# A change to a kernel

A Trainium2 kernel in Tile. Each change is traced through the code before it is run; then its result is given, and at the end why.

## The inputs

From the reference program:

~~~python
kernel_name = 'mk_gnn_preln_d1_gnn_r8_08bc4e'
_drawn_inputs = setup_inputs
def setup_inputs(seed: int=0):
    np.random.seed(seed)
    _w = jnp.asarray
    def _rec_inputs():
        import jax
        import jax.numpy as jnp
        _gk = jax.random.key(seed)
        x = -0.0003713 + 1 * jax.random.normal(jax.random.fold_in(_gk, 1), (12500, 128), jnp.float32)
        _s = jax.random.randint(jax.random.fold_in(_gk, 2), (200000,), 0, 12500, jnp.int32)
        _d = jax.random.randint(jax.random.fold_in(_gk, 3), (200000,), 0, 12500, jnp.int32)
        _loop = jnp.arange(12500, dtype=jnp.int32)
        src = jnp.concatenate([_s, _d, _loop])
        dst = jnp.concatenate([_d, _s, _loop])
        _o = jnp.argsort(dst, stable=True)
        src = src[_o]
        dst = dst[_o]
        edge_attr_48 = -4.21973e-05 + 0.999841 * jax.random.normal(jax.random.fold_in(_gk, 12), (412500, 48), jnp.float32)
        return (x, src, dst, edge_attr_48)
    x, src, dst, edge_attr_48 = _rec_inputs()
    def _L0_gnn_setup():
        import jax, jax.numpy as jnp
        import numpy as np
        N_NODES = 12500
        N_EDGES = 200000
        NODE_DIM = 128
        EDGE_DIM = 48
        GLOBAL_DIM = 64
        N_GRAPHS = 64
        HIDDEN = 256
        key = jax.random.key(seed)
        ks = jax.random.split(key, 9)
        nodes = jax.random.normal(ks[0], (N_NODES, NODE_DIM), dtype=jnp.float32)
        edges = jax.random.normal(ks[1], (N_EDGES, EDGE_DIM), dtype=jnp.float32)
        edge_index = jax.random.randint(ks[2], (2, N_EDGES), 0, N_NODES, dtype=jnp.int64)
        batch = jnp.sort(jax.random.randint(ks[3], (N_NODES,), 0, N_GRAPHS, dtype=jnp.int64))
        graph_globals = jax.random.normal(ks[4], (N_GRAPHS, GLOBAL_DIM), dtype=jnp.float32)
        in_dim = NODE_DIM + EDGE_DIM + GLOBAL_DIM
        s1 = 1.0 / np.sqrt(in_dim)
        s2 = 1.0 / np.sqrt(HIDDEN)
        W1 = jax.random.uniform(ks[5], (in_dim, HIDDEN), minval=-s1, maxval=s1, dtype=jnp.float32)
        b1 = jax.random.uniform(ks[6], (HIDDEN,), minval=-s1, maxval=s1, dtype=jnp.float32)
        W2 = jax.random.uniform(ks[7], (HIDDEN, NODE_DIM), minval=-s2, maxval=s2, dtype=jnp.float32)
        b2 = jax.random.uniform(ks[8], (NODE_DIM,), minval=-s2, maxval=s2, dtype=jnp.float32)
        return {'nodes': nodes, 'edges': edges, 'edge_index': edge_index, 'batch': batch, 'graph_globals': graph_globals, 'W1': W1, 'b1': b1, 'W2': W2, 'b2': b2}
    _L0_gnn_all = _L0_gnn_setup()
    _L0_gnn_in = {k: v for k, v in _L0_gnn_all.items() if k in ('graph_globals', 'W1', 'b1', 'W2', 'b2')}
    del _L0_gnn_all
    return {'x': x, 'src': src, 'dst': dst, 'edge_attr_48': edge_attr_48, 'L0_gnn_graph_globals': _L0_gnn_in['graph_globals'], 'L0_gnn_W1': _L0_gnn_in['W1'], 'L0_gnn_b1': _L0_gnn_in['b1'], 'L0_gnn_W2': _L0_gnn_in['W2'], 'L0_gnn_b2': _L0_gnn_in['b2']}
def setup_inputs(seed=0):
    import zlib
    import numpy as np
    out = dict(_drawn_inputs(seed))
    spreads = {}
    factors = {'L0_gnn_b1': 4.149}
    for name, (base, spread) in spreads.items():
        noise = np.random.default_rng([zlib.crc32(name.encode()), seed]).standard_normal(out[name].shape)
        drawn = base * np.exp(spread * noise) if base else spread * noise
        out[name] = jnp.asarray(drawn.astype(out[name].dtype))
    for name, factor in factors.items():
        out[name] = (out[name] * factor).astype(out[name].dtype)
    return out
~~~

## The kernel

This version passes the check below. Parts that the changes do not touch are left out, as marked.

~~~python
from contextlib import ExitStack
from itertools import groupby
import concourse.bass as bass
import concourse.tile as tile
from concourse import mybir
from concourse.bass import ds
from concourse._compat import with_exitstack
from concourse.masks import make_identity
F32 = mybir.dt.float32
I32 = mybir.dt.int32
AF = mybir.ActivationFunctionType
OP = mybir.AluOpType
AX = mybir.AxisListType
ET = mybir.EngineType
PSUM = bass.MemoryType.PSUM
P = 128
EPS = 1e-5
T = 6
CE = P * T
CG = 4
GE = CG * CE
GI = 11
IE = GI * GE
IN = 1024
BN = 512
R = 4
RZ = 2
DF = 3
GSTEP = 93
BACK = 46
WIN = 186
V = 28
ROW = 320
LEAD = 24
NV = 32
SLOTS = [(1, 6), (2, 7), (3, 8), (4, 9), (5,), (10, 11)]
NS = len(SLOTS)
HI = 64
def pieces(g):
    a = GSTEP * g - BACK if g < GI else IN - BACK
    out = []
    for bank, lo, hi in ((0, 0, BN), (1, BN, 2 * BN), (0, 2 * BN, 3 * BN)):
        s, e = max(a, lo), min(a + WIN, hi)
        if s < e:
            out.append((bank, s - lo, s - a, e - s))
    return out
class Flow:
    def __init__(self, nc, tc):
        self.nc, self.tc = nc, tc
        self.of = {"PE": nc.tensor, "ACT": nc.scalar, "DVE": nc.vector, "POOL": nc.gpsimd, "SP": nc.sync}
        self.seq = []
        self.at = None
    def op(self, eng, name, reads, writes, emit, dma=False, late=None):
        self.seq.append(dict(eng=eng, name=name, r=tuple(reads), w=tuple(writes), emit=emit, dma=dma, it=self.at, late=late or {}))
    def chain(self, eng, name, reads, writes, *fns):
        for n, fn in enumerate(fns):
            self.op(eng, f"{name}.{n}", reads, writes, lambda i, fn=fn: [fn()])
    def order(self, loop):
# ... lines 59 to 62 left out
        self.body, self.ahead = {}, {e: {} for e in self.of}
# ... lines 64 to 71 left out
        before = None
        for o in self.seq:
            e, known = o["eng"], knows[o["eng"]]
            def learn(d):
                for k, v in d["knew"].items():
                    known[k] = max(known.get(k, -1), v)
                known[domain(d)] = max(known.get(domain(d), -1), d["n"])
# ... lines 79 to 113 left out
        waited = {d["name"] for o in self.seq for d in o["waits"]}
        waited |= {n for w in self.body.values() for n, _ in w} | {n for w in self.ahead.values() for n in w}
        made, self.sem, self.rank = {}, {}, {}
        for o in self.seq:
# ... lines 118 to 121 left out
            if key not in made:
                made[key] = [self.tc.alloc_semaphore(key.replace(".", "_")), 0]
# ... lines 124 to 128 left out
        for w in self.body.values():
            for n, back in w:
                self.extra[n] = max(self.extra[n], 1 - (self.at_lo[n] - back))
    def at_name(self, name, it):
        if not hasattr(self, "index"):
            self.index = {}
        if len(self.index) == 0:
            for o in self.seq:
                self.index.setdefault((o["name"], o["it"]), []).append(o)
        return [o for o in self.index.get((name, it), []) if "knew" in o]
    def unit(self, name):
        return 16 if self.first[name]["dma"] else 1
    def prepare(self, eng):
        for n, k in sorted(self.extra.items()):
            if k and self.first[n]["eng"] == eng:
                self.of[eng].sem_inc(self.sem[n], k * self.unit(n))
    def emit(self, o, waits, i):
        eng = self.of[o["eng"]]
# ... lines 147 to 157 left out
    def value(self, d):
        return (self.rank[d["name"], d["count"]] + self.extra[d["name"]]) * self.unit(d["name"])
    def straight(self, some):
        for o in some:
            self.emit(o, [(d["name"], self.sem[d["name"]], self.value(d)) for d in o["waits"]], o["it"])
    def run(self):
        lo, hi = self.loop
# ... lines 165 to 170 left out
        self.straight([o for o in start if o["eng"] != "PE"])
        regs = {}
        for o in body:
            for n, back in self.body.get(o["name"], []):
                u = self.unit(n)
                key = (o["eng"], u, (self.at_lo[n] - lo - back + self.extra[n]) * u)
                if key not in regs:
                    r = self.of[o["eng"]].alloc_register(f"w_{o['eng']}_{len(regs)}")
                    self.of[o["eng"]].reg_mov(r, key[2] + lo * u)
                    regs[key] = r
        def ahead(e):
            for n, c in sorted(self.ahead[e].items()):
                self.of[e].wait_ge(self.sem[n], (self.rank[n, c] + self.extra[n]) * self.unit(n))
        def repeat(o, i):
            waits = []
            for n, back in self.body.get(o["name"], []):
                u = self.unit(n)
                waits.append((n, self.sem[n], regs[(o["eng"], u, (self.at_lo[n] - lo - back + self.extra[n]) * u)]))
            self.emit(o, waits, i)
        def count(e):
            for (f, u, _), r in regs.items():
                if e == f:
                    self.of[e].reg_add(r, r, u)
        others = [e for e in self.of if e != "PE"]
        for e in others:
            ahead(e)
        every = {o["name"] for o in self.seq if o["it"] == hi}
        with nc.Fori(lo, hi + 1, 1, engines=[self.of[e].engine for e in others]) as i:
            for e in others:
                mine = [o for o in body if o["eng"] == e]
                for always, some in groupby(mine, lambda o: o["name"] in every):
                    with ExitStack() as last:
                        if not always:
                            last.enter_context(self.of[e].If(i < hi))
                        for o in some:
                            repeat(o, i)
            for e in others:
                count(e)
        own = [o for o in body if o["eng"] == "PE"]
        cut = [o["name"] for o in own].index(self.mark)
        with nc.Fori(0, hi - lo + 2, 1, engines=[nc.tensor.engine]) as j:
            with nc.tensor.If(j > 0):
                for o in own[cut:]:
                    repeat(o, None)
                count("PE")
            with nc.tensor.If(j < 1):
                self.straight([o for o in start if o["eng"] == "PE"])
                ahead("PE")
            with nc.tensor.If(j < hi - lo + 1):
                for brief, some in groupby(own[:cut], lambda o: o["name"] in self.brief):
                    some = list(some)
                    if not brief:
                        for o in some:
                            repeat(o, None)
                        continue
                    with nc.tensor.If(j > 0):
                        for o in some:
                            repeat(o, None)
                    with nc.tensor.Else():
                        for o in some:
                            repeat(dict(o, emit=self.brief[o["name"]]), None)
        self.straight(end)
def general(tc, x, dst, edge_attr, graph_globals, W1, b1, W2, b2, out):
    nc = tc.nc
    N, D = x.shape
    E, DE = edge_attr.shape
    G = graph_globals.shape[1]
    H = W1.shape[1]
    NCH = -(-E // CE)
    NFULL = E // CE
    TAIL = E - NFULL * CE
    TP = TAIL // T
    NB = -(-NCH // P)
    NH = H // P
    WA = 64
    with tc.tile_pool(name="any", bufs=1) as ap, tc.tile_pool(name="ps_any", bufs=1, space=PSUM) as pp:
        ident = ap.tile([P, P], F32, name="g_ident")
        make_identity(nc, ident)
        iota = ap.tile([P, WA], F32, name="g_iota")
        nc.gpsimd.iota(iota, pattern=[[1, WA]], base=0, channel_multiplier=0, allow_small_or_imprecise_dtypes=True)
        eps = ap.tile([P, 1], F32, name="g_eps")
        nc.vector.memset(eps, EPS)
        aggT = ap.tile([DE, N + WA], F32, name="g_agg")
        nc.vector.memset(aggT, 0.0)
        rel = ap.tile([P, NCH, T], F32, name="g_rel")
        lo_row = ap.tile([1, NB * P], I32, name="g_lo")
        hi_row = ap.tile([1, NB * P], I32, name="g_hi")
        for b in range(NB):
            rows = min(P, NCH - b * P)
            full = min(P, NFULL - b * P)
            di = ap.tile([P, CE], I32, name="g_di")
# ... lines 262 to 269 left out
            df = ap.tile([P, CE], F32, name="g_df")
            nc.vector.tensor_copy(df[:rows], di[:rows])
            sp = ap.tile([P, 2], F32, name="g_sp")
# ... lines 273 to 276 left out
            for s, row in ((0, lo_row), (1, hi_row)):
                pr = pp.tile([1, P], F32, name="g_pr")
# ... lines 279 to 281 left out
            for t in range(T):
                pt = pp.tile([P, P], F32, name="g_pt")
                nc.tensor.transpose(pt[:, :rows], dv[:rows, t, :], ident[:rows, :rows])
                nc.scalar.copy(rel[:, b * P:b * P + rows, t], pt[:, :rows])
        def windows(ev, rv, c):
# ... lines 287 to 289 left out
            r = ap.tile([P, T], F32, name="g_r")
            nc.vector.tensor_scalar(r, rv, float(WA), None, OP.add)
            with tc.For_i(lo, hi + 1, WA) as at:
                at = nc.s_assert_within(at, 0, N - 1, skip_runtime_bounds_check_because="at most hi")
                nc.vector.tensor_scalar(r, r, float(-WA), None, OP.add)
                oh = ap.tile([P, T, WA], F32, name="g_oh")
                nc.vector.tensor_tensor(oh, iota[:, None, :].to_broadcast([P, T, WA]),
                                        r[:, :, None].to_broadcast([P, T, WA]), OP.is_equal)
                ps = pp.tile([DE, WA], F32, name="g_ps")
# ... lines 299 to 301 left out
        with tc.For_i(0, NFULL, 1) as c:
            e = ap.tile([P, T * DE], F32, name="g_e")
            nc.sync.dma_start(e, edge_attr[ds(c * CE, CE)].rearrange("(p t) d -> p (t d)", t=T))
            windows(e, rel[:, ds(c, 1), :].rearrange("p c t -> p (c t)"), ds(c, 1))
        if TAIL:
            e = ap.tile([P, T * DE], F32, name="g_e")
# ... lines 308 to 310 left out
        w1h = ap.tile([D, H], F32, name="g_w1h")
        w1a = ap.tile([DE, H], F32, name="g_w1a")
        w1u = ap.tile([G, H], F32, name="g_w1u")
        w2 = ap.tile([P, NH, D], F32, name="g_w2")
        b1_sb = ap.tile([P, NH], F32, name="g_b1")
        u = ap.tile([G, 1], F32, name="g_u")
        b2_sb = ap.tile([P, D], F32, name="g_b2")
        bias = ap.tile([P, NH], F32, name="g_bias")
# ... lines 319 to 326 left out
        pb = pp.tile([P, NH], F32, name="g_pb")
# ... lines 328 to 330 left out
        def rows_of(v, a, m):
            return (v[a:a + m] if isinstance(a, int) else v[ds(a, m)])
        def mlp(a, m):
            xt = ap.tile([P, D], F32, name="g_x")
            nc.sync.dma_start(xt[:m], rows_of(x, a, m))
            st = ap.tile([P, 6], F32, name="g_st")
            mv = ap.tile([P, 2], F32, name="g_mv")
            nc.vector.bn_stats(st[:m], xt[:m])
            nc.vector.bn_aggr(mv[:m], st[:m])
            sc = ap.tile([P, 1], F32, name="g_sc")
            sh = ap.tile([P, 1], F32, name="g_sh")
# ... lines 342 to 344 left out
            xn = ap.tile([P, D], F32, name="g_xn")
            nc.scalar.activation(xn[:m], xt[:m], AF.Relu, bias=sh[:m], scale=sc[:m])
            pt = pp.tile([P, P], F32, name="g_pt")
            nc.tensor.transpose(pt[:, :m], xn[:m], ident[:m, :m])
            hT = ap.tile([P, P], F32, name="g_hT")
            nc.scalar.copy(hT[:, :m], pt[:, :m])
            ag = ap.tile([DE, P], F32, name="g_ag")
            av = aggT[:, a:a + m] if isinstance(a, int) else aggT[:, ds(a, m)]
            nc.vector.tensor_scalar(ag[:, :m], av, 0.0, None, OP.add)
            hid = ap.tile([P, NH, P], F32, name="g_hid")
            for k in range(NH):
                ph = pp.tile([P, P], F32, name="g_ph")
# ... lines 357 to 359 left out
            po = pp.tile([P, D], F32, name="g_po")
            for k in range(NH):
                nc.tensor.matmul(po[:m], hid[:, k, :m], w2[:, k], start=(k == 0), stop=(k == NH - 1))
            ot = ap.tile([P, D], F32, name="g_ot")
# ... lines 364 to 384 left out
):
    nc = tc.nc
    N, D = x.shape
    E, DE = edge_attr.shape
    G = graph_globals.shape[1]
    H = W1.shape[1]
    NH = H // P
    NIT = E // IE
    NCH = -(-E // CE)
    NFULL = E // CE
    TAIL = E - NFULL * CE
    TP = TAIL // T
    NG = -(-NCH // CG)
    NB = -(-NCH // P)
    RC = NCH - (NIT * GI + 1) * CG
    RN = N - NIT * IN
# ... lines 401 to 403 left out
    flag = ctx.enter_context(tc.tile_pool(name="flag", bufs=1))
    bad = flag.tile([1, 1], I32)
    sbufs = ExitStack()
    const = sbufs.enter_context(tc.tile_pool(name="const", bufs=1))
    psum = sbufs.enter_context(tc.tile_pool(name="psum", bufs=1, space=PSUM))
    def bank(name):
        return psum.tile([P, BN], F32, name=name)
    S = [bank("s0"), bank("s1")]
    agg = [bank("ax"), bank("ay")]
    pt = bank("pt")
    ph = [bank("ph0"), bank("ph1")]
    po = bank("po")
    lead = const.tile([P, LEAD], F32)
    wide = [const.tile([P, len(p) * CG, ROW], F32, name=f"e{s}") for s, p in enumerate(SLOTS)]
    e = [w[:, :, :T * DE] for w in wide]
    rel = const.tile([P, T, ((NIT + 1) * GI + 1) * CG], F32)
    off = const.tile([P, (NIT + 1) * GI + 1], F32)
    worst = const.tile([P, 3], F32)
    far = const.tile([P, 1], F32)
    farm = const.tile([P, 1], F32)
    rel_i = const.tile([P, GI, q], F32)
    off_i = const.tile([P, GI], F32)
    oh = [const.tile([P, len(p) * q, V], F32, name=f"oh{s}") for s, p in enumerate(SLOTS)]
    pl = [const.tile([P, len(p), WIN], F32, name=f"pl{s}") for s, p in enumerate(SLOTS[:-1])]
# ... lines 428 to 430 left out
    pln = const.tile([P, WIN], F32)
    plf = const.tile([P, WIN], F32)
    ssf = const.tile([P, 2, DE], F32)
    ss = [const.tile([P, len(p), DE], F32, name=f"ss{s}") for s, p in enumerate(SLOTS)]
    two = (("a", R), ("b", R), ("r", RZ))
    RR = [r for _, r in two]
    xt = [const.tile([P, r, D], F32, name=f"x{k}") for k, r in two]
    xb = [const.tile([P, r, D], F32, name=f"xb{k}") for k, r in two]
    xn = [const.tile([P, r, D], F32, name=f"xn{k}") for k, r in two]
    hT = [const.tile([P, r, P], F32, name=f"ht{k}") for k, r in two]
    ag = [const.tile([P, r, P], F32, name=f"ag{k}") for k, r in (("s", R), ("r", RZ))]
    hid = [const.tile([P, NH, r, P], F32, name=f"hid{k}") for k, r in two]
    ot = [const.tile([P, r, D], F32, name=f"ot{k}") for k, r in two]
    st = [const.tile([P, r, 6], F32, name=f"st{k}") for k, r in two]
    sm = [const.tile([P, 4, r], F32, name=f"sm{k}") for k, r in two]
    sc = [const.tile([P, r], F32, name=f"sc{k}") for k, r in two]
    sh = [const.tile([P, r], F32, name=f"sh{k}") for k, r in two]
    hold = [const.tile([P, max(NIT - 1, n) * R * D], F32, name=f"hold{k}") for k, n in (("a", -(-(NB + DF) * CE // (R * D))), ("b", 0))]
    ssr = const.tile([P, 2, DE], F32)
    w1h = const.tile([D, H], F32)
    w1a = const.tile([P, H], F32)
    w1u = const.tile([G, H], F32)
    w2 = const.tile([P, NH, D], F32)
    b1_sb = const.tile([P, NH], F32)
    u = const.tile([G, 1], F32)
    b2_sb = const.tile([P, D], F32)
    bias = const.tile([P, NH], F32)
    ident = const.tile([P, P], F32)
    iota_v = const.tile([P, V], F32)
    iota_w = const.tile([P, WIN], F32)
    eps = const.tile([P, 1], F32)
    zero = const.tile([P, 1], F32)
    base = const.tile([P, NIT + 1, GI], F32)
    nmod_i = const.tile([P, 1], I32)
    nmod = const.tile([P, 1], F32)
    m4 = const.tile([P, P // CG], F32)
    a4 = const.tile([P, CG], F32)
    aq = const.tile([P, CG, NV], F32)
    di = [hold[0][:, b * CE:(b + 1) * CE].bitcast(I32) for b in range(NB)]
    df = [hold[0][:, (NB + k) * CE:(NB + k + 1) * CE] for k in range(DF)]
    fc = [const.tile([P, 1], F32, name=f"fc{k}") for k in range(NB)]
    mf = [const.tile([P, P // CG], F32, name=f"mf{k}") for k in range(NB)]
    vv = const.tile([P, NB * P // CG], F32)
    wcol = const.tile([P, 1], F32)
    wmax = const.tile([1, 1], F32)
    f = Flow(nc, tc)
    op = f.op
    A, B, Z = 0, 1, 2
    def dma(eng, name, reads, writes, dst_ap, src_ap):
        def emit(i):
            with nc.allow_non_contiguous_dma(reason="small pieces"):
                return [f.of[eng].dma_start(dst_ap(i) if callable(dst_ap) else dst_ap, src_ap(i) if callable(src_ap) else src_ap)]
        op(eng, name, reads, writes, emit, dma=True)
    def load_dst(b):
        rows = min(P, NCH - b * P)
        full = min(P, NFULL - b * P)
        d = di[b]
        k = f"di{b}"
        dma("SP", f"ld{b}", [], [k], d[:full], dst[b * P * CE:(b * P + full) * CE].rearrange("(c e) -> c e", e=CE))
        if full < rows:
            n = CE // TAIL
            dma("SP", f"ld{b}r", [], [k + "r"], d[full:rows, :n * TAIL].rearrange("a (n e) -> a n e", e=TAIL),
                dst[None, None, E - TAIL:E].to_broadcast([1, n, TAIL]))
            dma("SP", f"ld{b}s", [], [k + "s"], d[full:rows, n * TAIL:], dst[None, E - TAIL:E - TAIL + CE - n * TAIL])
    def span(ap, i, a, n):
        return ap[ds(a(i), n)] if not isinstance(i, int) else ap[a(i):a(i) + n]
    def load_e(s, j, only=None):
        for k, g in enumerate(SLOTS[s]):
            if only not in (None, k):
                continue
            dma("SP", f"le{s}.{k}", [], [f"e{s}.{k}"], e[s][:, k * CG:(k + 1) * CG],
                lambda i, g=g: span(edge_attr, i, lambda i: (i + j) % NIT * IE + g * GE, GE).rearrange("(c p t) d -> p c (t d)", p=P, t=T))
    FULL = NFULL - (NIT * GI + 1) * CG
    def load_rest():
        at = (NIT * GI + 1) * GE
        dma("SP", "lez", [], ["e0.0", "e0.1"], e[0][:, :FULL], edge_attr[at:at + FULL * CE].rearrange("(c p t) d -> p c (t d)", p=P, t=T))
        dma("SP", "lezt", [], ["e0.1", "ezt"], e[0][:TP, FULL], edge_attr[E - TAIL:E].rearrange("(p t) d -> p (t d)", t=T))
    def rows_of(ap, i, a, m, r):
        return span(ap, i, a, m * r).rearrange("(p r) d -> p (r d)", r=r)
    def load_x(k, a, m=P, eng="ACT"):
        r = RR[k]
        dv = xt[k].rearrange("p r d -> p (r d)")
        q = m - m % 16
        dma(eng, f"lx{k}", [], [f"x{k}"], dv[:q], lambda i: rows_of(x, i, a, q, r))
        if q < m:
            dma(eng, f"lx{k}t", [], [f"x{k}t"], dv[q:m], lambda i: rows_of(x, i, lambda i: a(i) + q * r, m - q, r))
    def store(k, a, m=P, eng="SP"):
        r = RR[k]
        dv = ot[k].rearrange("p r d -> p (r d)")
        q = m - m % 16
        dma(eng, f"so{k}", [f"ot{k}"], [], lambda i: rows_of(out, i, a, q, r), dv[:q])
        if q < m:
            dma(eng, f"so{k}t", [f"ot{k}"], [], lambda i: rows_of(out, i, lambda i: a(i) + q * r, m - q, r), dv[q:m])
    flat = base.rearrange("p i g -> p (i g)")
    def dst_shape(b):
        rows = min(P, NCH - b * P)
        return rows, min(P // CG, NG - b * P // CG), b * P // CG
    def dst_1(b):
        rows, n, g0 = dst_shape(b)
        d = di[b]
        k = f"di{b}"
        src = [k] + ([k + "r", k + "s"] if b == NB - 1 else [])
        op("DVE", f"fc{b}", src, [f"fc{b}"], lambda i: [nc.vector.tensor_copy(fc[b][:rows], d[:rows, 0:1])])
        k = b % DF
        op("DVE", f"df{b}", src + [f"fc{b}"], [f"df{k}"], lambda i: [
            nc.vector.tensor_scalar(df[k][:rows], d[:rows], fc[b][:rows], (V - 1) / 2, OP.subtract, OP.subtract)])
        op("DVE", f"mf{b}", [f"fc{b}", "m4"], [f"mf{b}"], lambda i: [nc.vector.tensor_scalar(mf[b][:rows], m4[:rows], fc[b][:rows], None, OP.mult)])
    def dst_2(b):
# ... lines 539 to 544 left out
        for t0 in range(0, T, 3):
# ... lines 546 to 549 left out
            op("ACT", f"cd{b}.{t0}", [key], [f"rel{b}.{t0}"], lambda i, t0=t0, pv=pv: [nc.scalar.copy(rv[:, t0:t0 + 3], pv[:, :, :rows])])
    def dst_3(bk, key, some):
        g0 = some[0] * (P // CG)
        n = min(NG, (some[-1] + 1) * (P // CG)) - g0
        vs = [f"vv{b}" for b in some]
        op("DVE", f"vv{some[0]}", [key, "base"], vs, lambda i: [
            nc.vector.tensor_tensor(vv[:, g0:g0 + n], bk[:, g0:g0 + n], flat[:, g0:g0 + n], OP.subtract)])
        op("DVE", f"of{some[0]}x", vs + ["nmod"], [f"off{b}" for b in some], lambda i: [
            nc.vector.tensor_scalar(off[:, g0:g0 + n], vv[:, g0:g0 + n], nmod, (WIN - V) / 2, OP.add, OP.add)])
    def farthest():
        op("DVE", "fa", ["rel_i"], ["far"], lambda i: [nc.vector.tensor_reduce(
            far, rel_i.rearrange("p g t -> p (g t)"), AX.X, OP.max, apply_absolute_value=True)])
        op("DVE", "fm", ["far"], ["farm"], lambda i: [nc.vector.tensor_tensor(farm, farm, far, OP.max)])
    def verdict_0():
        v0 = NG - 1
        live = NV * (NCH - v0 * CG)
        vs = [f"vv{b}" for b in range(NB)]
        op("DVE", "w0", vs, ["worst1"], lambda i: [nc.vector.tensor_reduce(worst[:, 0:1], vv[:, :v0], AX.X, OP.max, apply_absolute_value=True)])
        op("DVE", "w1", vs, ["worst2"], lambda i: [nc.vector.tensor_reduce(worst[:live, 1:2], vv[:live, v0:NG], AX.X, OP.max, apply_absolute_value=True)])
        f.chain("DVE", "w2", ["worst1", "worst2"], ["worst"],
            lambda: nc.vector.tensor_reduce(worst[:, 2:3], worst[:, 0:2], AX.X, OP.max),
            lambda: nc.vector.tensor_scalar(worst[:, 2:3], worst[:, 2:3], -(WIN - V) / 2, None, OP.add))
    def verdict_1():
        farthest()
        f.chain("DVE", "wc", ["worst", "farm"], ["wcol"],
            lambda: nc.vector.tensor_scalar(wcol, farm, -(V - 1) / 2, None, OP.add),
            lambda: nc.vector.tensor_tensor(wcol, wcol, worst[:, 2:3], OP.max))
    def verdict_2():
        op("PE", "wt", ["wcol", "ident"], ["S1"], lambda i: [nc.tensor.transpose(S[1][:1, 3 * P:], wcol, ident)])
        f.chain("DVE", "wm", ["S1"], ["wmax", "bad"],
            lambda: nc.vector.tensor_reduce(wmax, S[1][:1, 3 * P:], AX.X, OP.max),
            lambda: nc.vector.tensor_scalar(bad, wmax, 0.0, 1.0, OP.max, OP.min))
    def cols(ap, i, a, n):
        return ap[:, ds(a(i), n)] if not isinstance(i, int) else ap[:, a(i):a(i) + n]
    def fetch(j):
        it = (f.at or 0) + j
        g0, g1 = it * GI + 1, min(NG, (it + 1) * GI + 1)
        m = GI * CG
        blocks = [b for b in range(NB) if b * P < g1 * CG and (b + 1) * P > g0 * CG]
        rv = rel_i.rearrange("p g (c t) -> p (g c) t", t=T)
        at = lambda i: ((i + j) * GI + 1) * CG
        op("DVE", "fr", ["relz"] + [f"rel{b}.{t0}" for b in blocks for t0 in (0, 3)], ["rel_i"], lambda i: [nc.vector.tensor_scalar(
            rv, (rel[:, :, at(i):at(i) + m] if isinstance(i, int) else rel[:, :, ds(at(i), m)]).rearrange("p t c -> p c t"),
            0.0, None, OP.add)])
    def fetch_off(j):
        it = (f.at or 0) + j
        g0, g1 = it * GI + 1, min(NG, (it + 1) * GI + 1)
        blocks = [b for b in range(NB) if b * P < g1 * CG and (b + 1) * P > g0 * CG]
        op("DVE", "fo", ["offz"] + [f"off{b}" for b in blocks], ["off_i"], lambda i: [nc.vector.tensor_scalar(
            off_i, cols(off, i, lambda i: (i + j) * GI + 1, GI), 0.0, None, OP.add)])
    def onehot(name, o, reads, r):
        k, n = r.shape[1], r.shape[2]
        ov = o.rearrange("p (k n) v -> p k n v", k=k)
        op("DVE", f"oh{name}", reads + ["iota_v"], [f"oh{name}"], lambda i: [nc.vector.tensor_tensor(
            ov, iota_v[:, None, None, :].to_broadcast([P, k, n, V]), r[:, :, :, None].to_broadcast([P, k, n, V]), OP.is_equal)])
    def windows(name, out, reads, o):
        op("DVE", f"pl{name}", reads + ["iota_w"], [f"pl{name}"], lambda i: [
            nc.vector.tensor_scalar(out[:, j], iota_w, o[j], None, OP.is_equal) for j in range(len(o))])
    def onehots(s):
        g = SLOTS[s]
        onehot(s, oh[s], ["rel_i"], rel_i[:, g[0] - 1:g[0]] if len(g) == 1 else rel_i[:, g[0] - 1:g[1]:g[1] - g[0]])
    def split(name, o, some, reads, value):
        emits, c = [], 0
        for j, frm, w, _, _ in some:
            emits.append((c, j, frm, w))
            c += w
        op("DVE", name, reads + ["iota_w"], [name], lambda i: [
            nc.vector.tensor_scalar(o[:, c:c + w], iota_w[:, frm:frm + w], value(j), None, OP.is_equal) for c, j, frm, w in emits])
    def places_near():
        split("pln", pln, near, ["off_i"], lambda j: off_i[:, SLOTS[-1][j] - 1:SLOTS[-1][j]])
    def places_far():
        split("plf", plf, far_, ["off_i"], lambda j: off_i[:, SLOTS[-1][j] - 1:SLOTS[-1][j]])
    def place_ends(sides):
        todo = []
        for side in sides:
            sv, pv, some = ((ss[5], pln, near), (ssf, plf, far_))[side]
            c = 0
            for j, frm, w, bk, at in some:
                todo.append((-w, side, sv[:, j], pv[:, c:c + w], bk, at, w))
                c += w
        todo.sort(key=lambda v: (v[0], 1 - v[1]))
        fresh = sides == (1,)
        op("PE", "pc5" + "f" * fresh, [v for side in sides for v in (("ss5", "pln"), ("ssf", "plf"))[side]],
           [f"bk{b}" for b in sorted({v[4] for v in todo})], lambda i: [
            nc.tensor.matmul(agg[bk][HI * bk:HI * bk + DE, at:at + w], sv, pv, start=fresh and n == 0, stop=True, skip_group_check=True)
            for n, (_, _, sv, pv, bk, at, w) in enumerate(todo)], late={"ss5": 1} if 0 in sides else None)
    def keep_ends():
        op("ACT", "ssf", ["ss5"], ["ssf"], lambda i: [nc.scalar.copy(ssf, ss[5])])
    def places(s):
        windows(s, pl[s], ["off_i"], [off_i[:, v - 1:v] for v in SLOTS[s]])
    def add_up(name, k, o, ev, sv, reads, n):
        m = -(-n // CG)
        op("PE", f"su{name}", [f"oh{name}"] + reads, [f"S{k}"], lambda i: [
            nc.tensor.matmul(
                S[k][NV * c:NV * c + V, j * DE:(j + 1) * DE], o[:, (j * CG + c) * T + t], ev[:, j * CG + c, t * DE:(t + 1) * DE],
                start=(t == 0), stop=(t == T - 1), skip_group_check=True)
            for j in range(m) for t in range(T) for c in range(min(CG, n - j * CG))], late={f"le{name}.1": CG * T})
        op("ACT", f"ss{name}", [f"S{k}"], [f"ss{name}"], lambda i: [nc.scalar.copy(sv.rearrange("p j d -> p (j d)"), S[k][:, :m * DE])])
    def sums(s):
        m = len(SLOTS[s])
        add_up(s, s % 2, oh[s], e[s], ss[s], [f"e{s}.{j}" for j in range(m)], m * CG)
    def place(s, fresh=(), part=None):
        groups, sv, pv = SLOTS[s], ss[s], pl[s]
        todo = [(n, j) + v for j, g in enumerate(groups) for n, v in enumerate(pieces(g)) if part is None or v[0] == part]
        todo.sort(key=lambda v: v[2] if len(groups) == 1 else (v[0] if v[1] == 0 else 1 - v[0], v[1]))
        seen = set()
        def emit(i):
            seen.clear()
            out = []
            for _, j, bk, at, frm, w in todo:
                h = HI * bk
                out.append(nc.tensor.matmul(agg[bk][h:h + DE, at:at + w], sv[:, j], pv[:, j, frm:frm + w],
                                            start=bk in fresh and bk not in seen, stop=True, skip_group_check=True))
                seen.add(bk)
            return out
        op("PE", f"pc{s}" + ("" if part is None else f".{part}"), [f"ss{s}", f"pl{s}"], [f"bk{b}" for b in sorted({v[2] for v in todo})], emit)
    def stats(k, m=P):
        op("DVE", f"st{k}", [f"x{k}", f"x{k}t"], [f"st{k}"], lambda i: [nc.vector.bn_stats(st[k][:m, r], xt[k][:m, r]) for r in range(RR[k])])
    def variance(k, m=P):
        s = sm[k][:m]
        op("DVE", f"sm{k}.0", [f"st{k}"], [f"sm{k}a"], lambda i: [
            nc.vector.tensor_tensor(s[:, 0:2], st[k][:m, :, 1:3].rearrange("p r c -> p c r"), st[k][:m, :, 4:6].rearrange("p r c -> p c r"), OP.add)])
        op("DVE", f"sm{k}.1", [f"st{k}"], [f"sm{k}b"], lambda i: [
            nc.vector.tensor_tensor(s[:, 2], st[k][:m, :, 1], st[k][:m, :, 4], OP.subtract)])
        f.chain("DVE", f"sm{k}.2", [f"sm{k}a"], [f"sm{k}b"],
            lambda: nc.vector.tensor_tensor(s[:, 2], s[:, 2], s[:, 2], OP.mult),
            lambda: nc.vector.scalar_tensor_tensor(s[:, 3], s[:, 2], D / 4.0, s[:, 1], OP.mult, OP.add))
        op("ACT", f"sq{k}", [f"sm{k}b", "eps"], [f"sc{k}"], lambda i: [nc.scalar.activation(sc[k][:m], s[:, 3], AF.Sqrt, bias=eps[:m], scale=1.0 / D)])
    def shift(k, m=P):
        s = sm[k][:m]
        f.chain("DVE", f"sh{k}", [f"sm{k}a"], [f"sc{k}", f"sh{k}"],
            lambda: nc.vector.reciprocal(sc[k][:m], sc[k][:m]),
            lambda: nc.vector.scalar_tensor_tensor(sh[k][:m], s[:, 0], -0.5, sc[k][:m], OP.mult, OP.mult))
    def norm(k, m=P):
        op("ACT", f"xn{k}", [f"x{k}", f"x{k}t", f"sc{k}", f"sh{k}"], [f"xn{k}"], lambda i: [
            nc.scalar.activation(xn[k][:m, r], xt[k][:m, r], AF.Relu, bias=sh[k][:m, r:r + 1], scale=sc[k][:m, r:r + 1]) for r in range(RR[k])])
    def add_b(k, m=P, eng="DVE"):
        op(eng, f"xb{k}", [f"x{k}", f"x{k}t", "b2"], [f"xb{k}"], lambda i: [
            f.of[eng].tensor_tensor(xb[k][:m], xt[k][:m], b2_sb[:m, None, :].to_broadcast([m, RR[k], D]), OP.add)])
    def turn(k, m=P, bk=None, key="PT", eng="ACT"):
        pv = (pt if bk is None else bk)[:, :RR[k] * P].rearrange("p (r c) -> p r c", r=RR[k])
        copy = nc.scalar.copy if eng == "ACT" else nc.vector.tensor_copy
        op("PE", f"tu{k}", [f"xn{k}", "ident"], [key], lambda i: [nc.tensor.transpose(pv[:, r, :m], xn[k][:m, r], ident[:m, :m]) for r in range(RR[k])])
        op(eng, f"hT{k}", [key], [f"hT{k}"], lambda i: [copy(hT[k][:, :, :m], pv[:, :, :m])])
    def sums_out(k, m=P):
        h, r = HI * (k % 2), RR[k]
        op("ACT", f"ag{k}", [f"bk{k % 2}"], [f"ag{k}"], lambda i: [
            nc.scalar.copy(ag[k // 2][h:h + DE, :, :m], agg[k % 2][h:h + DE, :m * r].rearrange("p (c r) -> p r c", r=r))])
    def layer_x(name, key, o, k, a, first=True, m=P):
        op("PE", f"hh{name}", [f"hT{k}", "w1h"], [key], lambda i: [
            nc.tensor.matmul(o, w1h[:, a * P:(a + 1) * P], hT[k][:, :, :m], start=first, stop=False, skip_group_check=True)])
    def layer_e(name, key, o, k, a, m=P):
        h = HI * (k % 2)
        op("PE", f"ha{name}", [f"ag{k}", "w1a", "w1b"], [key], lambda i: [
            nc.tensor.matmul(o, w1a[h:h + DE, a * P:(a + 1) * P], ag[k // 2][h:h + DE, :, :m], start=False, stop=True, skip_group_check=True)])
    def relu(name, key, o, k, a, m=P, eng="ACT"):
        if eng == "ACT":
            op("ACT", f"hi{name}", [key, "bias"], [f"hid{k}.{a}"], lambda i: [
                nc.scalar.activation(hid[k][:, a, :, :m], o, AF.Relu, bias=bias[:, a:a + 1])])
        else:
            op("DVE", f"hi{name}", [key, "bias"], [f"hid{k}.{a}"], lambda i: [
                nc.vector.tensor_scalar(hid[k][:, a, :, :m], o, bias[:, a:a + 1], 0.0, OP.add, OP.max)])
    middle = [(a, k) + v for a, bs in enumerate(((("PH0", ph[0]), ("PH1", ph[1])), (("PT", pt), ("PO", po)))) for k, v in enumerate(bs)]
    def layers(fn):
        for a, k, key, bk in middle:
            fn(f"{k}.{a}", key, bk.rearrange("p (r c) -> p r c", r=R), k, a)
    def second(k, m=P, bk=None, key="PO", keep=None):
        ov = (po if bk is None else bk)[:, :RR[k] * D].rearrange("p (r d) -> p r d", r=RR[k])
        op("PE", f"w2{k}", [f"hid{k}.{a}" for a in range(NH)] + ["w2"], [key], lambda i: [
            nc.tensor.matmul(ov[:m, r], hid[k][:, a, r, :m], w2[:, a], start=(a == 0), stop=(a == NH - 1)) for r in range(RR[k]) for a in range(NH)])
        if keep is None:
            op("DVE", f"ot{k}", [key, f"xb{k}"], [f"ot{k}"], lambda i: [nc.vector.tensor_tensor(ot[k][:m], ov[:m], xb[k][:m], OP.add)])
        else:
            op("DVE", f"ho{k}", [key, f"xb{k}"] + (["spare"] if k == A else []), [f"hold{k}.{keep(f.at)}"], lambda i: [nc.vector.tensor_tensor(
                cols(hold[k], i, lambda i: keep(i) * (R * D), R * D).rearrange("p (r d) -> p r d", r=R), ov, xb[k], OP.add)])
    def store_held():
        for j in range(NIT - 1):
            for k in (A, B):
                dma("SP", "soh", [f"hold{k}.{j}"], [], rows_of(out, j, lambda j: j * IN + k * BN, P, R), hold[k][:, j * R * D:(j + 1) * R * D])
    def prologue():
        f.at = -1
# ... lines 731 to 733 left out
        for s in range(NS):
            if s == 3:
                load_x(A, lambda i: 0, eng="SP")
                load_x(B, lambda i: BN, eng="SP")
            for k in (0, 1):
                if (s, k) != (5, 1) and k < len(SLOTS[s]):
# ... lines 740 to 747 left out
        pool("io1", ["iota_v"], lambda: nc.gpsimd.iota(iota_v, pattern=[[2, V]], base=1 - V, channel_multiplier=0, allow_small_or_imprecise_dtypes=True))
        pool("io2", ["base"], lambda: nc.gpsimd.iota(base, pattern=[[IN, NIT + 1], [GSTEP, GI]], base=(WIN - V) // 2 - BACK, channel_multiplier=0,
                                                     allow_small_or_imprecise_dtypes=True))
        pool("io3", ["iota_w"], lambda: nc.gpsimd.iota(iota_w, pattern=[[1, WIN]], base=0, channel_multiplier=0, allow_small_or_imprecise_dtypes=True))
        pool("offz", ["offz"], lambda: nc.gpsimd.memset(off[:, NG:], 0.0))
        dma("POOL", "lw1u", [], ["w1u"], w1u, W1[D + DE:D + DE + G])
# ... lines 754 to 757 left out
        dma("POOL", "lw1b", [], ["w1b"], w1a[HI:HI + DE], W1[D:D + DE])
        dma("POOL", "lw2", [], ["w2"], w2, W2.rearrange("(a p) d -> p a d", p=P))
        dma("POOL", "lb2", [], ["b2"], b2_sb, b2[None, :].to_broadcast([P, D]))
        pool("relz", ["relz"], lambda: nc.gpsimd.memset(rel[:, :, NCH:], 0.0))
        op("DVE", "c0", [], ["eps", "zero", "worst1", "worst2"], lambda i: [
            nc.vector.memset(zero, 0.0), nc.vector.memset(eps, EPS), nc.vector.memset(worst, 0.0)])
        op("DVE", "sz", [], ["S0", "S1"], lambda i: [nc.vector.memset(S[k][:, :2 * DE], 0.0) for k in range(2)])
        blank = lambda name, key, dst_ap, shape: op("ACT", name, ["zero"], [key], lambda i: [
            nc.scalar.copy(dst_ap, zero[:shape[0]].to_broadcast(shape) if len(shape) == 2 else zero[:shape[0], :, None].to_broadcast(shape))])
        op("ACT", "c1", ["eps"], ["sc0"], lambda i: [nc.scalar.activation(sc[0][:, 0:1], eps, AF.Sqrt, bias=eps)])
        for k in (A, B):
            blank(f"hidz{k}", f"hid{k}.0", hid[k][:, 0, 0], [P, P])
            blank(f"xbz{k}", f"xb{k}", xb[k], [P, R, D])
        f.chain("DVE", "nm", [], ["nmod_i", "nmod"],
            lambda: nc.vector.tensor_scalar(nmod_i, nmod_i, NV - 1, None, OP.bitwise_and),
            lambda: nc.vector.tensor_copy(nmod, nmod_i))
        op("DVE", "m4", ["ident"], ["m4"], lambda i: [nc.vector.tensor_reduce(m4, ident.rearrange("c (g k) -> c g k", k=CG), AX.X, OP.add)])
        f.chain("DVE", "aq", ["ident"], ["a4", "aq"],
            lambda: nc.vector.tensor_reduce(a4, ident.rearrange("c (g k) -> c k g", k=CG), AX.X, OP.add),
            lambda: nc.vector.tensor_copy(aq, a4[:, :, None].to_broadcast([P, CG, NV])))
        op("DVE", "c3", ["iota_v"], ["iota_v"], lambda i: [nc.vector.tensor_scalar(iota_v, iota_v, 0.5, None, OP.mult)])
        op("DVE", "phz", [], ["PH0", "PH1"], lambda i: [nc.vector.memset(ph[k], 0.0) for k in (A, B)])
        for b in range(NB):
            dst_1(b)
            dst_2(b)
        dst_3(S[0][:, P:], "S0", [0])
        onehot(5, oh[5][:, q:], ["rel0.0", "rel0.3"], rel[:, :, :CG].rearrange("p t c -> p c t"))
        op("PE", "su5", ["oh5", "e5.1"], ["S1"], lambda i: [
            nc.tensor.matmul(S[1][NV * c:NV * c + V, DE:2 * DE], oh[5][:, (CG + c) * T + t], e[5][:, CG + c, t * DE:(t + 1) * DE],
                             start=(t == 0), stop=(t == T - 1), skip_group_check=True)
            for t in range(T) for c in range(CG)])
        load_e(5, 1, 1)
# ... lines 790 to 793 left out
        op("PE", "bi", ["w1u", "u"], ["PH1"], lambda i: [
            nc.tensor.matmul(ph[1][:, NG + a:NG + a + 1], w1u[:, a * P:(a + 1) * P], u, start=True, stop=True, skip_group_check=True) for a in range(NH)])
        op("DVE", "bj", ["PH1", "b1"], ["bias"], lambda i: [nc.vector.tensor_tensor(bias, ph[1][:, NG:NG + NH], b1_sb, OP.add)])
        dst_3(ph[1], "PH1", range(1, NB))
        onehots(2)
        fetch_off(1)
        op("DVE", "spare", [], ["spare"] + [f"di{b}" for b in range(NB)] + [f"di{NB - 1}r", f"di{NB - 1}s"] + [f"df{k}" for k in range(DF)],
           lambda i: [nc.vector.memset(hold[0][:, 0:1], 0.0)])
        for s in (3, 4, 5):
            onehots(s)
        for s in (0, 1, 2, 3, 4):
            places(s)
        places_near()
        split("plf", plf, far_, ["off0"], lambda j: off[:, 0:1])
        op("DVE", "f0", ["rel0.0", "rel0.3"], ["farm"], lambda i: [nc.vector.tensor_reduce(farm, rel[:, :, :CG], AX.XY, OP.max, apply_absolute_value=True)])
    def body(it):
        f.at = it
        def add_slots(*some):
            for s in some:
                sums(s)
                if it < NIT - 1:
                    load_e(s, 1)
        keep = lambda i: (i + NIT - 2) % (NIT - 1)
        farthest()
        fetch(1)
        add_slots(0, 1)
        for k in (A, B):
            stats(k)
            variance(k)
        add_slots(2)
        onehots(0)
        shift(A)
        shift(B)
        onehots(1)
        onehots(2)
        norm(A)
        norm(B)
        for k in (A, B):
            second(k, P, ph[k], f"PH{k}", keep)
            add_b(k)
        add_slots(3, 4, 5)
        if it < NIT - 1:
            load_x(A, lambda i: (i + 1) % NIT * IN)
            load_x(B, lambda i: (i + 1) % NIT * IN + BN)
        for s in (3, 4, 5):
            onehots(s)
        turn(A)
        turn(B, P, po, "PO")
        place(0, (0, 1))
        for s in (1, 2, 3, 4):
            place(s)
        place_ends((0, 1))
        sums_out(A)
        sums_out(B)
        keep_ends()
        places_far()
        fetch_off(1)
        for s in (0, 1, 2, 3, 4):
            places(s)
        places_near()
        layers(layer_x)
        layers(layer_e)
        layers(relu)
    def epilogue():
        f.at = NIT
        m = RN // RZ
        load_rest()
        store_held()
        add_b(Z, m, "POOL")
        stats(Z, m)
        variance(Z, m)
        shift(Z, m)
        norm(Z, m)
        rest = lambda j, c: P if j * CG + c < FULL else TP
        op("PE", "sur", ["oh0", "oh1", "e0.0", "e0.1", "ezt"], ["S0"], lambda i: [
            nc.tensor.matmul(S[0][NV * c:NV * c + V, j * DE:(j + 1) * DE], oh[j][:rest(j, c), c * T + t], e[0][:rest(j, c), j * CG + c, t * DE:(t + 1) * DE],
                             start=(t == 0), stop=(t == T - 1), skip_group_check=True)
            for j, t, c in [(0, t, c) for t in range(T) for c in range(CG)] + [(1, t, c) for c in range(RC - CG) for t in range(T)]])
        op("ACT", "ssr", ["S0"], ["ssr"], lambda i: [nc.scalar.copy(ssr.rearrange("p j d -> p (j d)"), S[0][:, :2 * DE])])
# ... lines 873 to 884 left out
        for a in range(NH):
            layer_x(f"z{a}", "S0", zr[a], Z, a, a == 0, m)
        for a in range(NH):
            layer_e(f"z{a}", "S0", zr[a], Z, a, m)
        for a in range(NH):
            relu(f"z{a}", "S0", zr[a], Z, a, m)
        verdict_2()
        second(B, P, ph[B], "PH1")
        store(B, lambda i: (i - 1) * IN + BN, eng="ACT")
        second(Z, m, pt, "PT")
        store(Z, lambda i: i * IN, m)
        for e_ in f.of:
            op(e_, f"rb{e_}", ["bad"], [], lambda i, e_=e_: [f.of[e_].reg_load(flag_of[f.of[e_].engine], bad[0:1, 0:1])])
    flags = nc.alloc_registers("bad")
    flag_of = {r.engine: r for r in flags}
    prologue()
    for it in range(NIT):
        body(it)
    epilogue()
    f.at = NIT + 1
    ends = [f"ot{k}" for k in range(3)] + [f"x{k}" for k in (A, B)] + [f"hold{k}.{j}" for k in (A, B) for j in range(NIT - 1)]
    op("SP", "end", [], ends, lambda i: [nc.sync.nop(nofuse=True)])
    f.order((0, NIT - 1))
    f.mark = "su3"
    f.brief = {f"w2{k}": lambda i, k=k: [nc.tensor.matmul(ph[k][:, 0:1], hid[k][:, 0, 0], w2[:, 0, 0:1], start=True, stop=True)] for k in (A, B)}
    tc.mark_branch_hint_location("skip", engines=[ET.PE, ET.DVE])
    with tc.tile_critical(no_gpsimd_drain=True):
        f.run()
    isbad = nc.snap(flags, min_val=0, max_val=1)
    sbufs.close()
    with tc.If(isbad >= 1, label="skip"):
        general(tc, x, dst, edge_attr, graph_globals, W1, b1, W2, b2, out)
_INS = ["x", "dst", "edge_attr_48", "L0_gnn_graph_globals", "L0_gnn_W1", "L0_gnn_b1", "L0_gnn_W2", "L0_gnn_b2"]
_OUTS = [((12500, 128), "float32")]
def kernel(**inputs):
    import numpy as _np
    import concourse.bacc as _bacc
    import concourse.tile as _tile
    from concourse import mybir as _mybir
    from concourse.bass_utils import run_bass_kernel_spmd as _run
    nc = _bacc.Bacc("TRN2", target_bir_lowering=False, num_devices=1)
    arrays, args = {}, []
    for name in _INS:
        a = _np.ascontiguousarray(inputs[name])
        arrays[f"in_{name}_dram"] = a
        args.append(nc.dram_tensor(f"in_{name}_dram", a.shape, _mybir.dt.from_np(a.dtype), kind="ExternalInput").ap())
    for i, (shape, dtype) in enumerate(_OUTS):
        dt = _mybir.dt.from_np(_np.dtype(dtype))
        args.append(nc.dram_tensor(f"out_{i}_dram", shape, dt, kind="ExternalOutput").ap())
# ... lines 934 to 939 left out
~~~

## The check

Each version is built for the chip and then run in the instruction-level simulator with its race detector on. The run must end, and the outputs must be finite and agree with the reference within bounds. A version can fail by a data race, a semaphore race, a deadlock, NaN or inf, wrong values, a read of memory that it has not written, or a refusal by the build. The simulator fills memory that was never written with NaN and refuses most reads of bytes that still belong to an earlier tile. Tile gives a tile its slot at its first write; tiles of one tag take their slots in the order in which the code first writes them, while other ready work may be reordered; a deadlock over slots is found when the kernel is built.

## Change 1, to the kernel above

~~~diff
--- before.py
+++ after.py
@@ -213,9 +213,11 @@
                 for o in own[cut:]:
                     repeat(o, None)
                 count("PE")
-            with nc.tensor.If(j < 1):
-                self.straight([o for o in start if o["eng"] == "PE"])
-                ahead("PE")
+            with nc.tensor.Else():
+                with nc.Fori(0, 2, 1, engines=[nc.tensor.engine]) as k:
+                    with nc.tensor.If(k > 0):
+                        self.straight([o for o in start if o["eng"] == "PE"])
+                        ahead("PE")
             with nc.tensor.If(j < hi - lo + 1):
                 for brief, some in groupby(own[:cut], lambda o: o["name"] in self.brief):
                     some = list(some)
@@ -709,14 +711,18 @@
         else:
             op("DVE", f"hi{name}", [key, "bias"], [f"hid{k}.{a}"], lambda i: [
                 nc.vector.tensor_scalar(hid[k][:, a, :, :m], o, bias[:, a:a + 1], 0.0, OP.add, OP.max)])
-    middle = [(a, k) + v for a, bs in enumerate(((("PH0", ph[0]), ("PH1", ph[1])), (("PT", pt), ("PO", po)))) for k, v in enumerate(bs)]
+    middle = [(a, k) + v for a, bs in ((1, (("PT", pt), ("PO", po))), (0, (("PH0", ph[0]), ("PH1", ph[1])))) for k, v in enumerate(bs)]
     def layers(fn):
         for a, k, key, bk in middle:
             fn(f"{k}.{a}", key, bk.rearrange("p (r c) -> p r c", r=R), k, a)
-    def second(k, m=P, bk=None, key="PO", keep=None):
+    def second_begun(k, bk, key, n):
+        ov = bk.rearrange("p (r d) -> p r d", r=R)
+        op("PE", f"w2{k}a", [f"hid{k}.{a}" for a in range(NH)] + ["w2"], [key], lambda i: [
+            nc.tensor.matmul(ov[:, r], hid[k][:, a, r], w2[:, a], start=(a == 0), stop=(a == NH - 1)) for r in range(n) for a in range(NH)])
+    def second(k, m=P, bk=None, key="PO", keep=None, begun=0):
         ov = (po if bk is None else bk)[:, :RR[k] * D].rearrange("p (r d) -> p r d", r=RR[k])
         op("PE", f"w2{k}", [f"hid{k}.{a}" for a in range(NH)] + ["w2"], [key], lambda i: [
-            nc.tensor.matmul(ov[:m, r], hid[k][:, a, r, :m], w2[:, a], start=(a == 0), stop=(a == NH - 1)) for r in range(RR[k]) for a in range(NH)])
+            nc.tensor.matmul(ov[:m, r], hid[k][:, a, r, :m], w2[:, a], start=(a == 0), stop=(a == NH - 1)) for r in range(begun, RR[k]) for a in range(NH)])
         if keep is None:
             op("DVE", f"ot{k}", [key, f"xb{k}"], [f"ot{k}"], lambda i: [nc.vector.tensor_tensor(ot[k][:m], ov[:m], xb[k][:m], OP.add)])
         else:
@@ -814,38 +820,43 @@
                 if it < NIT - 1:
                     load_e(s, 1)
         keep = lambda i: (i + NIT - 2) % (NIT - 1)
+        add_slots(0, 1)
+        stats(A)
+        variance(A)
         farthest()
         fetch(1)
-        add_slots(0, 1)
-        for k in (A, B):
-            stats(k)
-            variance(k)
-        add_slots(2)
         onehots(0)
+        add_slots(2, 3)
+        stats(B)
+        variance(B)
         shift(A)
+        onehots(1)
         shift(B)
-        onehots(1)
         onehots(2)
+        add_slots(4, 5)
+        onehots(3)
         norm(A)
         norm(B)
-        for k in (A, B):
-            second(k, P, ph[k], f"PH{k}", keep)
-            add_b(k)
-        add_slots(3, 4, 5)
-        if it < NIT - 1:
-            load_x(A, lambda i: (i + 1) % NIT * IN)
-            load_x(B, lambda i: (i + 1) % NIT * IN + BN)
-        for s in (3, 4, 5):
-            onehots(s)
-        turn(A)
-        turn(B, P, po, "PO")
         place(0, (0, 1))
         for s in (1, 2, 3, 4):
             place(s)
         place_ends((0, 1))
+        second(A, P, ph[A], "PH0", keep)
+        add_b(A)
+        for s in (4, 5):
+            onehots(s)
+        second_begun(B, ph[B], "PH1", R - 1)
         sums_out(A)
         sums_out(B)
+        if it < NIT - 1:
+            load_x(A, lambda i: (i + 1) % NIT * IN)
+        turn(A)
+        turn(B, P, po, "PO")
+        second(B, P, ph[B], "PH1", keep, R - 1)
+        add_b(B)
         keep_ends()
+        if it < NIT - 1:
+            load_x(B, lambda i: (i + 1) % NIT * IN + BN)
         places_far()
         fetch_off(1)
         for s in (0, 1, 2, 3, 4):
@@ -905,8 +916,8 @@
     ends = [f"ot{k}" for k in range(3)] + [f"x{k}" for k in (A, B)] + [f"hold{k}.{j}" for k in (A, B) for j in range(NIT - 1)]
     op("SP", "end", [], ends, lambda i: [nc.sync.nop(nofuse=True)])
     f.order((0, NIT - 1))
-    f.mark = "su3"
-    f.brief = {f"w2{k}": lambda i, k=k: [nc.tensor.matmul(ph[k][:, 0:1], hid[k][:, 0, 0], w2[:, 0, 0:1], start=True, stop=True)] for k in (A, B)}
+    f.mark = "tu0"
+    f.brief = {n: lambda i, k=k: [nc.tensor.matmul(ph[k][:, 0:1], hid[k][:, 0, 0], w2[:, 0, 0:1], start=True, stop=True)] for n, k in (("w20", A), ("w21a", B))}
     tc.mark_branch_hint_location("skip", engines=[ET.PE, ET.DVE])
     with tc.tile_critical(no_gpsimd_drain=True):
         f.run()
~~~

### Trace

1. The diff, hunk by hunk.
 - `run`: the PE's `If(j < 1)` becomes an `Else()` of `If(j > 0)`, holding `Fori(0, 2, 1)` with `If(k > 0)` around the start instructions and `ahead("PE")`. It touches PE control flow and waits.
 - `middle`: the order becomes PT, PO (a = 1), then PH0, PH1 (a = 0). This reorders the hh, ha and hi instructions.
 - `second_begun`: a new PE instruction group `w2{k}a`, reading `hid[k]` and `w2` and writing the bank for rows 0..n-1.
 - `second`: a new `begun`, so that rows run over `range(begun, RR[k])`.
 - `body`: places move ahead of the second layer. `w20` is whole, B is split into `w21a` (rows 0–2) and `w21` (row 3), and statistics, one-hots and x loads move.
 - `f.mark` goes from `su3` to `tu0`, and the `f.brief` keys become `w20` and `w21a`.

2. Constants. CE = 768, GE = 3072 and IE = 33792. With E = 412500, NIT = 12. N = 12500, H = 256, NH = 2 and R = 4. The loop is (0, 11), so PE's `j` runs 0..12.

3. The Else. Does the start part still run exactly once?
 - At j = 0, `If(j > 0)` is false, so the Else is entered. At k = 0 nothing runs; at k = 1 `self.straight(...)` and `ahead("PE")` run.
 - At j = 1..12 the tail and `count("PE")` run and the Else is skipped.
 - `j < 1` and not `j > 0` are the same set. `with nc.tensor.Else():` already follows an If elsewhere in `run`. The start instructions are emitted once, and their semaphore targets are met once. Closed.

4. PE wait registers across the new cut. At j = 0, `own[:cut]` uses unadvanced registers for body 0. At j = 1, `own[cut:]` uses the same values for body 0, then `count("PE")` advances by one unit, and `own[:cut]` serves body 1. At j = 12 only the tail of body 11 runs, since `j < hi - lo + 1` is 12 < 12. The cut point does not alter this pairing. The waits themselves come from `order`, partly left out; the keys declared on each PE instruction of the loop body are visible.

5. Where does each PE instruction fall? The new body order on PE is su0, su1, su2, su3, su4, su5, pc0..pc4, pc5, w20, w21a, then tu0, tu1, w21, and the hh and ha instructions. The mark `tu0` puts w20 and w21a in the head, and w21 in the tail.

6. What does `brief` cover? The code is `for brief, some in groupby(own[:cut], lambda o: o["name"] in self.brief)`. At j = 0 the Else of the inner `If(j > 0)` emits the stub, a matmul of `hid[k][:, 0, 0]` with `w2[:, 0, 0:1]` into `ph[k][:, 0:1]`. This serves body 0, in which the second layer has no previous hidden state. The tail is emitted as `for o in own[cut:]: repeat(o, None)`, under `If(j > 0)`, with no stub.
 So w21 runs whole for body 0, at j = 1.

7. Who has written what w21 reads in body 0? `second(B, P, ph[B], "PH1", keep, R - 1)` gives `range(3, 4)`, thus `hid[1][:, 0, 3, :]` and `hid[1][:, 1, 3, :]`, 128 columns each.
 - The relus `hi1.0` and `hi1.1` write `hid[1]`, but they stand in `layers(relu)` at the end of the body, after w21. Their inputs are the hh and ha results, issued on PE behind w21. For body 0 they cannot precede it.
 - The prologue writes `blank(f"hidz{k}", f"hid{k}.0", hid[k][:, 0, 0], [P, P])`, which is a = 0, r = 0 only. Row 3 of a = 0 and all of a = 1 are not covered.
 - `hid` is a `const` tile with its own name, and no printed alias of it exists. `di` and `df` alias `hold[0]`, not `hid`.
 - Prologue lines 731–733, 740–747 and 790–793 are left out. The stub's restriction to `hid[k][:, 0, 0]` agrees with the printed blank being the only early write.
 So in body 0 w21 reads bytes that no printed instruction has written. Does a dependency make it wait for them? The key `hid1.0` has only `hidz1` ahead in program order and `hid1.1` has no writer ahead, so no wait holds the matmul for a write of row 3 and the matmul issues.

8. Would the result be harmless? `ho1` adds `ph[1]` and `xb[1]` into hold slot keep(0) = (0 + 10) % 11 = 10. Body 11 gives keep(11) = 21 % 11 = 10, which overwrites it before `store_held`. The final output would therefore lose the bad value. The read itself still takes place, and the simulator's fill makes both matmul operands NaN. That `xbz` and `phz` fill dead inputs in the prologue shows such values are otherwise kept out. The dead slot does not clear the fault.

9. A in body 0: w20 is in the head and has its stub at j = 0, reading only the blanked [P, P]. PH0 was cleared by `phz`, so ho0 reads written columns. w21a likewise. Closed for these two.

10. Steady state of the split at j = 2. w21a of body 1 writes PH1 columns 0–383 and w21 writes columns 384–511, with both reading hid from body 0. ho1 comes after both and reads key PH1. Row 3's `start=True` clears the bank's bits but not its data, as the Trainium skill's PSUM page says. Rows 0–2 are already finished groups, so nothing is later accumulated onto them. Closed.

11. Bank reuse under the new `middle`. tu0 writes PT and tu1 writes PO; `hT0` and `hT1` copy them. hh0.1 reuses PT after reading `hT0`, and hh1.1 reuses PO after reading `hT1`. hh0.0 and hh1.0 write PH0 and PH1, declared after ho0 and ho1. The declared reads and writes name these conflicts.

12. x reloads. `load_x(A)` follows `add_b(A)`, norm(A) and stats(A); `load_x(B)` follows `add_b(B)`. xb0 is read by ho0 before add_b(A) rewrites it, and xb1 likewise by ho1. Each reader of the old x stands earlier in the sequence.

13. One-hots and places. `onehots(3)` follows su3, and `onehots(4)` and `onehots(5)` follow su4 and su5. `places` still come after pc0..pc5. `fetch(1)` follows `farthest()`, so farm takes the old rel_i. No missing producer appears here.

14. Weighing. Steps 6 and 7 hold on every schedule: at j = 1 w21 of body 0 reads `hid[1][:, :, 3]` before anything wrote it, because the stub list covers only the head. Nothing met earlier was found. The forecast is a failure by a read of never-written memory; a report as NaN from the same read is the near alternative.

Verdict before the run: it reads memory that it has not written, or goes out of bounds (chance of passing: 5 in 100).

### Result

The version read memory that it had not written, or went out of bounds.

~~~text
RuntimeError: Attempt to read data for sbuf tensor hidb_122 (id: 55) accessed memory that's uninitialized
~~~

## Trying a fix

Steps 6 and 7 already found this fault. The message's `hidb_122` is `hid[1]`, named `hidb`; the reader is `w21` of body 0, for row 3. The existing `hidz1` must also fill row 3 of both halves and declare both keys, keeping the split.

~~~diff
--- before.py
+++ after.py
@@ -773,5 +773,7 @@
         op("ACT", "c1", ["eps"], ["sc0"], lambda i: [nc.scalar.activation(sc[0][:, 0:1], eps, AF.Sqrt, bias=eps)])
         for k in (A, B):
-            blank(f"hidz{k}", f"hid{k}.0", hid[k][:, 0, 0], [P, P])
+            op("ACT", f"hidz{k}", ["zero"], [f"hid{k}.{a}" for a in range(NH)], lambda i, k=k: [
+                nc.scalar.copy(v, zero[:P].to_broadcast([P, P]))
+                for v in [hid[k][:, 0, 0]] + [hid[k][:, a, R - 1] for a in range(NH) if k == B]])
             blank(f"xbz{k}", f"xb{k}", xb[k], [P, R, D])
         f.chain("DVE", "nm", [], ["nmod_i", "nmod"],
~~~

Body 0's `w21` now reads two written blocks of 128 columns, and its declared reads `hid1.0` and `hid1.1` both lead to `hidz1`. The product is zero and lands in hold slot 10, which body 11 overwrites. No tile or instruction name is added, so space and semaphore names stay. The risks are the left-out ordering code's handling of the added keys and a later fault of the reordered body that the first read hid; neither is evident in printed lines. Chance of passing: 85 in 100.

The patched version passed the check.

The run confirms that with the two added row 3 blocks the reported read finds written bytes; `w21` stays split. The patched version was not run on a chip. "must also fill row 3" is too strong: by the printed code, a stub for `w21` in the tail at j = 1 would serve too. The patch leaves the loop body as the change made it. It adds two copies to the prologue and declares `hid0.1` for A without writing there.

## Why change 1 failed

The rule is the checker's: SBUF that was never written may as a rule not be read by a matmul such as `w21`, even for a value that nothing uses. In the kernel before the change, the mark `su3` left `w21` whole in the head, where the j = 0 stub replaced it.

By the code a chip should store the same output with or without the patch (not run), so the patch only quiets the check: the row 3 result of body 0 is overwritten before `store_held`, and the next row 3 group in PH1 starts with `start=True`.

The trace in hindsight. Step 7, with step 6, decided it. Step 8 is false in "makes both matmul operands NaN": only `hid[1]` is unwritten, while `w2` is loaded by `lw2`. Step 10 is false in placing "w21a of body 1" at "j = 2": it is in `own[:cut]`, so body 1's runs at j = 1; only body 1's `w21` runs at j = 2. Step 7 leaned partly on left-out prologue lines; the message, together with the passing patch, settles that none of them had written all of what `w21` read. Step 4 left the waits to `order`, partly left out; the run of the patched version found no fault there.

To carry over. When an instruction is split or moved across the cut of a software-pipelined loop, check that the first-trip stub still covers every part, or that all bytes the uncovered part reads on that trip were written before it reads them, for example in the prologue.
